# A change to a kernel

A Trainium2 kernel in raw Bass. Each change is traced through the code before it is run; then its result is given, and at the end why.

## The inputs

From the reference program:

~~~python
kernel_name = 'mk_xattn_ffn_d2_seqx_r8_d050d2'
~~~

The reference program's inputs, by name, type and shape:

~~~text
x: float32 [16, 128, 128]
ctx_1024: float32 [16, 128, 128]
fside_BxSx4_0: float32 [16, 128, 4]
L0_xattn_Wq: float32 [1024, 128]
L0_xattn_bq: float32 [1024]
L0_xattn_Wk: float32 [1024, 128]
L0_xattn_bk: float32 [1024]
L0_xattn_Wv: float32 [1024, 128]
L0_xattn_bv: float32 [1024]
L0_xattn_Wo: float32 [128, 1024]
L0_xattn_bo: float32 [128]
L0_xattn_Wg: float32 [16, 8]
L0_xattn_bg: float32 [16]
L0_ffn_w1: float32 [512, 128]
L0_ffn_b1: float32 [512]
L0_ffn_w2: float32 [128, 512]
L0_ffn_b2: float32 [128]
L1_xattn_igate_kernel: float32 [384, 8]
L1_xattn_igate_bias: float32 [8]
L1_xattn_fgate_kernel: float32 [384, 8]
L1_xattn_fgate_bias: float32 [8]
L1_ffn_router_w: float32 [128, 16]
L1_ffn_gate_w: float32 [16, 128, 64]
L1_ffn_up_w: float32 [16, 128, 64]
L1_ffn_down_w: float32 [16, 64, 128]
L1_ffn_shared_gate_w: float32 [128, 128]
L1_ffn_shared_up_w: float32 [128, 128]
L1_ffn_shared_down_w: float32 [128, 128]
~~~

## The kernel

This version passes the check below. Parts that the changes do not touch are left out, as marked.

~~~python
from contextlib import ExitStack
import math
import concourse.bass as bass
from concourse import mybir
F32 = mybir.dt.float32
BF16 = mybir.dt.bfloat16
F16 = mybir.dt.float16
ALU = mybir.AluOpType
ACT = mybir.ActivationFunctionType
AX = mybir.AxisListType
P = 128
B = 16
H0 = 16
DK = 64
HD = H0 * DK
CH = HD // P
HG = 4
UN = H0 // HG
NG = 4
SIDES = 2
# ... lines 21 to 43 left out
W_UP = 64.0
G_UP = 4096.0
EXP_LN = "natural_log_exp_and_others"
NSPLIT = 3
def after(eng, sem, value):
    if isinstance(value, int) and value <= 0:
        return
    eng.wait_ge(sem, value)
class Order:
    def __init__(self, sem):
        self.eng, self.sem, self.n = None, sem, 0
# ... lines 55 to 76 left out
def build(nc, T, out, stage):
    ctx = ExitStack()
    with ctx:
        def sb(name, shape, dt=F32, where=ctx):
            return where.enter_context(nc.sbuf_tensor(name, shape, dt))
        x_sb = sb("x_sb", [P, B, P])
# ... lines 83 to 98 left out
        later = dict(
# ... lines 100 to 120 left out
            q_ready=ctx.enter_context(nc.semaphore("ffn_q_ready")),
# ... lines 122 to 149 left out
        else:
            s_out = ctx.enter_context(nc.semaphore("s_out"))
            with nc.Block() as block:
                @block.sync
                def _(sp):
                    sp.dma_start(out.rearrange("b s d -> s b d"), x_sb[:]).then_inc(s_out, 16)
                    sp.wait_ge(s_out, 16)
def attention_phases(nc, T, sb, scope, x_sb, ctx_sb, ctxT2, ident, identb, bnst, mv, rstd, later, steps):
    places = sb("places", [P, B + 1, P + 2 * NG], F32, scope)
# ... lines 159 to 165 stand in the diff
        biasT=sb("biasT", [P, 3 * CH], F32, scope),
        bo_row=sb("bo_row", [P, P], F32, scope),
        beta=places[:, :, 0:P],
        alpha=places[:, :, P:P + NG],
        gamma=places[:, :, P + NG:],
        least2=sb("least2", [P, 1], F32, scope),
        arg=sb("arg", [P, 2, NG, P], F32, scope),
# ... lines 173 to 175 left out
        emb2=sb("emb2", [P, 2, 2, NG, P], F16, scope),
        vx2=sb("vx2", [P, 2, 2, H0, DK + 1], F16, scope),
    )
    with ExitStack() as prep:
        prepare_phase(nc, T, sb, prep, x_sb, ctx_sb, ctxT2, ident, identb, bnst, mv, rstd, steps, **buf)
# ... lines 181 to 192 stand in the diff
    area = sb("area", [P, B, 2], F32, scope)
    repeat = sb("repeat", [P, NG, P], F32, scope)
    kinds = sb("kinds", [P, B, P], F32, scope)
    kind2 = sb("kind2", [P, 2], F32, scope)
# ... lines 197 to 231 left out
    psT = scope.enter_context(nc.psum_tensor("psT", [P, 3, 4, P], F32))
# ... lines 233 to 235 left out
        sem(n) for n in ("x_in", "ctx_in", "wo_in", "box_in", "wgh_in", "bias_in"))
# ... lines 237 to 239 left out
        sem(n) for n in ("lnshift_ready", "xn_dve", "xn_act", "xn_pool"))
    boxes_ready, repeat_ready, kinds_ready, beta_psum, beta_ready, picked_psum, picked_read, sizes_ready = (
        sem(n) for n in ("boxes_ready", "repeat_ready", "kinds_ready", "beta_psum", "beta_ready", "picked_psum", "picked_read", "sizes_ready"))
    tr_psum, hi_ready, lo_ready, wo_ready = sem("tr_psum"), sem("hi_ready"), sem("lo_ready"), sem("wo_ready")
    dist_ready, square_ready, clip_ready, log_ready, frac_ready, wave_ready, emb_hi, bias_psum, biasT_ready, bo_psum = (
        sem(n) for n in ("dist_ready", "square_ready", "clip_ready", "log_ready", "frac_ready", "wave_ready",
                         "emb_hi", "bias_psum", "biasT_ready", "bo_psum"))
    phase_ready, sizes_psum, angle_ready, rounds_ready, spin_ready, spin_floor, spin_hi_ready, spin2_ready = (
        sem(n) for n in ("phase_ready", "sizes_psum", "angle_ready", "rounds_ready", "spin_ready", "spin_floor",
                         "spin_hi_ready", "spin2_ready"))
    wider_ready, wider_psum, mix_read, mix2_ready, mixer_ready, spun_psum, spun_hi_ready, spun_ready, wgp_ready = (
        sem(n) for n in ("wider_ready", "wider_psum", "mix_read", "mix2_ready", "mixer_ready", "spun_psum",
                         "spun_hi_ready", "spun_ready", "wgp_ready"))
    XN_ACT, XN_POOL = 1, 1
    XN_DVE = 4 - XN_ACT - XN_POOL
# ... lines 255 to 260 stand in the diff
        return wT2[:, k, 0, 4 * half:4 * half + 4], wT2[:, k, 1, 4 * half:4 * half + 4], W_UP
    def flat(a):
        return a.rearrange("p g m -> p (g m)")
    picks = psA[:, 0:2].rearrange("p a (x t) -> p (a x) t", t=2)
# ... lines 265 to 273 left out
    with nc.Block() as block:
        @block.sync
        def _(sp):
            sp.dma_start(box[:], T["fside_BxSx4_0"].rearrange("b s c -> s b c")).then_inc(box_in, 16)
            sp.dma_start(x_sb[:], T["x"].rearrange("b s d -> s b d")).then_inc(x_in, 16)
# ... lines 279 to 283 left out
        def _(act):
# ... lines 285 to 289 left out
            nc.scalar.copy(half_of_kinds(0), columns_of_places()).then_inc(kinds_ready, 1)
            def beta_out(t):
                act.wait_ge(beta_psum, t + 1)
                nc.scalar.copy(beta[:, 4 * t:4 * t + 4], psB[:, t]).then_inc(beta_ready, 1)
            beta_out(0)
            act.wait_ge(sizes_psum, 1)
            nc.scalar.activation(angle[:], sizes_bank, ACT.Ln).then_inc(angle_ready, 1)
# ... lines 297 to 304 left out
            def evacuate(n):
                act.wait_ge(tr_psum, n + 1)
                hi, _, up = halves(n)
                nc.scalar.activation(hi, psT[:, n % 3], ACT.Copy, scale=up).then_inc(hi_ready, 1)
            def evacuate_wo(n):
                act.wait_ge(tr_psum, n + 1)
                nc.scalar.activation(woT[:, 4 * n - 56:4 * n - 52], psT[:, n % 3], ACT.Copy,
                                     scale=1.0 / W_UP).then_inc(wo_ready, 1)
# ... lines 313 to 324 left out
            nc.scalar.activation(arg[:], arg[:], ACT.Square).then_inc(square_ready, 1)
            evacuate(3)
            act.wait_ge(clip_ready, 1)
            nc.scalar.activation(arg[:], arg[:], ACT.Ln).then_inc(log_ready, 1)
            act.wait_ge(log_ready, 1)
            nc.scalar.activation(turns[:], arg[:], ACT.Copy, scale=CYCLES).then_inc(log_ready, 1)
            nc.scalar.preload_act_table(ACT.Sin)
            act.wait_ge(lnshift_ready, 1)
            for t in range(4):
                b = 4 * t + 3
                nc.scalar.activation(xn[:, b], x_sb[:, b], ACT.Identity, bias=lnshift[:, b:b + 1],
                                     scale=rstd[:, b:b + 1]).then_inc(xn_act, 1)
            evacuate(4)
            act.wait_ge(rounds_ready, 1)
            nc.scalar.activation(angle[:], rounds[:], ACT.Sin, scale=-TURN).then_inc(spin_ready, 1)
            evacuate(5)
            act.wait_ge(frac_ready, 1)
# ... lines 342 to 354 stand in the diff
        def _(pool):
            g = nc.gpsimd
            order = steps["pool"].on(pool)
            order.add(g.memset(ident[:], 0.0))
# ... lines 359 to 382 left out
            for t in range(4):
                b = 4 * t + 2
                g.tensor_scalar(xn[:, b], x_sb[:, b], mv[:, b, 0:1], rstd[:, b:b + 1],
                                ALU.subtract, ALU.mult).then_inc(xn_pool, 1)
# ... lines 387 to 399 left out
        def _(dve):
# ... lines 401 to 406 left out
            for z in range(SIDES):
                half = slice(z * P // SIDES, (z + 1) * P // SIDES)
# ... lines 409 to 495 left out
            def low_half(n):
                dve.wait_ge(hi_ready, n + 1)
                hi, lo, up = halves(n)
                v.scalar_tensor_tensor(out=lo, in0=psT[:, n % 3], scalar=up, in1=hi, op0=ALU.mult,
                                       op1=ALU.subtract).then_inc(lo_ready, 1)
# ... lines 501 to 508 left out
            v.scalar_tensor_tensor(out=flat(mix2[:]), in0=flat(mix_hi[:]), scalar=less_mix[:, 0:1],
                                   in1=flat(mix[:, 0]), op0=ALU.mult, op1=ALU.add).then_inc(mix2_ready, 1)
# ... lines 511 to 514 left out
            dve.wait_ge(square_ready, 1)
            v.tensor_scalar(arg[:], arg[:], least2[:, 0:1], None, ALU.max).then_inc(clip_ready, 1)
            dve.wait_ge(angle_ready, 2)
            order.then(v.tensor_scalar(rounds[:], turned[:], ROUND, None, ALU.add))
            v.scalar_tensor_tensor(out=rounds[:], in0=rounds[:], scalar=ROUND, in1=turned[:], op0=ALU.subtract,
                                   op1=ALU.subtract).then_inc(rounds_ready, 1)
# ... lines 521 to 525 left out
            v.scalar_tensor_tensor(out=flat(whole[:].rearrange("p b g m -> p (b g) m")),
                                   in0=flat(whole[:].rearrange("p b g m -> p (b g) m")), scalar=ROUND,
                                   in1=flat(turns[:].rearrange("p b g m -> p (b g) m")), op0=ALU.subtract,
                                   op1=ALU.subtract).then_inc(frac_ready, 1)
            for t in range(4):
                for b in range(4 * t, 4 * t + XN_DVE):
                    v.tensor_scalar(xn[:, b], x_sb[:, b], mv[:, b, 0:1], rstd[:, b:b + 1],
                                    ALU.subtract, ALU.mult).then_inc(xn_dve, 1)
            low_half(4)
            dve.wait_ge(spin_ready, 1)
            v.tensor_scalar(angle[:], angle[:], floor[:, 0:1], None, ALU.max).then_inc(spin_floor, 1)
            low_half(5)
            dve.wait_ge(spin_hi_ready, 1)
            v.scalar_tensor_tensor(out=spin2[:], in0=spin_hi[:], scalar=less_spin[:, 0:1], in1=angle[:],
# ... lines 540 to 546 stand in the diff
                    dve.wait_ge(bo_psum, 1)
                    order.add(v.tensor_tensor(bo_row[:], psA[:, 3], bo_in[:], ALU.add))
                dve.wait_ge(spun_hi_ready, c + 1)
                v.scalar_tensor_tensor(out=spun[:, :, 2 * c:2 * c + 2].rearrange("p j h n -> p j (h n)"),
# ... lines 551 to 554 left out
        def _(pe):
# ... lines 556 to 605 left out
            nc.tensor.transpose(psA[:, 3, 0:3 * CH], biases[:], ident[0:3 * CH, 0:3 * CH]).then_inc(bias_psum, 1)
# ... lines 607 to 636 left out
            for c in range(CH):
                mm = nc.tensor.matmul(psA[:, 3], biasT[:, 2 * CH + c:2 * CH + c + 1].to_broadcast([P, P]), woT[:, c],
                                      start=(c == 0), stop=(c == CH - 1))
            mm.then_inc(bo_psum, 1)
# ... lines 641 to 647 stand in the diff
    qT = sb("qT", [P, 2, CH, P], F32, scope)
    kT = sb("kT", [P, 2, CH, P], F32, scope)
    negmax = sb("negmax", [P, UN, HG], BF16, scope)
    prob = sb("prob", [P, 2, PAIR, P], F32, scope)
    gprob = sb("gprob", [P, 2, PAIR, P], F32, scope)
    gprob2 = sb("gprob2", [P, 2, 2, PAIR, P], F16, scope)
    rsum = sb("rsum", [P, 2, HG], F32, scope)
# ... lines 655 to 668 stand in the diff
    qp_psum, q_ready, kp_psum, k_ready, vp_psum, vhi_ready, v_ready = (
        sem(n) for n in ("qp_psum", "q_ready", "kp_psum", "k_ready", "vp_psum", "vhi_ready", "v_ready"))
# ... lines 671 to 678 stand in the diff
                         "geo_frac_ready"))
    wave_ready, emb_hi = sem("geo_wave_ready"), sem("geo_emb_hi")
    max_ready = sem("max_ready")
# ... lines 682 to 685 left out
    def heads(u):
        first = 2 * HG * (u // 2) + u % 2
# ... lines 688 to 692 left out
    def made(b):
        return not (isinstance(b, int) and b >= B)
    def flat(a):
        return a.rearrange("p g m -> p (g m)")
    def pair_flat(a):
        return a.rearrange("p b g m -> p (b g m)")
    with nc.Block() as block:
# ... lines 700 to 716 left out
        def _(pool):
            nc.clear_and_free_semaphores(steps["spent"])
            def gated():
                pool.sem_inc(pool_gate, 1)
            def low_emb(g, par):
                pool.wait_ge(emb_hi, g)
                gated()
                nc.gpsimd.tensor_tensor(emb2[:, par, 1], wave[:, par], emb2[:, par, 0],
                                        ALU.subtract).then_inc(emb_lo_odd if par else emb_lo_even, 2)
            def low_gprob(b, u):
                pool.wait_ge(gphi_ready, UN * b + u + 1)
                gated()
                pair, z = divmod(u, SIDES)
                nc.gpsimd.tensor_tensor(side(gprob2[:, pair, 1], z), side(gprob[:, pair], z),
                                        side(gprob2[:, pair, 0], z), ALU.subtract).then_inc(gplo_ready, 1)
# ... lines 732 to 735 left out
            def distance(g, par):
                after(pool, turns_ready, g - 3)
                after(pool, whole_ready, g - 3)
                after(pool, dist_ready, g - 2)
                gated()
                nc.gpsimd.tensor_copy(place_now[:], places[:, g]).then_inc(place_ready, 1)
                pool.wait_ge(place_ready, g - 1)
                gated()
                for n in range(NG):
                    ins = nc.gpsimd.tensor_scalar(arg[:, par, n], place_now[:, 0:P], place_now[:, P + n:P + n + 1],
                                                  place_now[:, P + NG + n:P + NG + n + 1], ALU.add, ALU.mult)
                ins.then_inc(dist_ready, 1)
            def square(g, par):
# ... lines 749 to 754 stand in the diff
                gated()
                nc.gpsimd.tensor_scalar(turns[:, par], arg[:, par], CYCLES, 0.0, ALU.mult,
                                        ALU.add).then_inc(turns_ready, 1)
            def spin_of(g, par):
                after(pool, geo_psum, UN * (g - 1))
                gated()
# ... lines 761 to 789 stand in the diff
            over_batches(nc.gpsimd, slots)
        @block.tensor
        def _(pe):
            mm_ = nc.tensor.matmul
            def upper(a):
                return a.bitcast(BF16).rearrange("p (n two) -> p n two", two=2)[:, :, 1]
            def rows_of(h):
                return slice(DK * (h % 2), DK * (h % 2) + DK)
# ... lines 798 to 805 left out
            def q_proj(b, half, into):
                transposed_proj(0, xT2, b, half, into, qp_psum)
            def k_proj(b, half, into):
                transposed_proj(1, ctxT2, b, half, into, kp_psum)
            def v_proj(b, half, into):
                for n, (x_part, w_part) in enumerate(((0, 0), (0, 1), (1, 0))):
                    mm = mm_(into[:], ctxT2[:, x_part, b], wT2[:, 2, w_part, 4 * half:4 * half + 4],
                             start=(n == 0), stop=(n == 2))
                mm.then_inc(vp_psum, 1)
            def maxima(par, pair):
                into = psM[pair]
# ... lines 817 to 829 left out
            def less_maxima(b, pair):
                for odd in range(2):
                    pe.wait_ge(negmax_ready, UN * b + 2 * pair + odd + 1)
                    for j in range(HG):
                        mm = mm_(psS[odd][:, j], negmax[:, 2 * pair + odd, j:j + 1].to_broadcast([P, P]), identb[:],
                                 start=False, stop=(j == HG - 1), skip_group_check=True)
                    mm.then_inc(score_psum, 1)
# ... lines 837 to 852 left out
            def pv(par, u):
                v = psV[:].rearrange("p a m -> p (a m)")
                for j, h in enumerate(heads(u)):
                    for p_part, v_part in ((0, 0), (0, 1), (1, 0)):
                        mm = mm_(v[:, j * (DK + 1):(j + 1) * (DK + 1)], gprob2[:, u // 2, p_part, HG * (u % 2) + j],
                                 vx2[:, par, v_part, h], start=(j == 0 and p_part + v_part == 0),
                                 stop=(j == HG - 1 and p_part == 1), skip_group_check=True)
                mm.then_inc(pv_psum, 1)
            def att_turn(par, half, into):
                for j in range(4):
                    c = 4 * half + j
                    mm = nc.tensor.transpose(into[:, j], att[:, par, 2 * c:2 * c + 2], ident[:])
# ... lines 865 to 871 stand in the diff
            def wait_pv(b, u):
                pe.wait_ge(v_ready, 2 * b + u // 2 + 1)
                pe.wait_ge(gplo_ready, UN * b + 2 * (u // 2) + 2)
                after(pe, att_ready, UN * b + u)
            q_proj(0, 0, aux[2])
            k_proj(0, 0, aux[0])
            q_proj(0, 1, first_q1)
            k_proj(0, 1, first_k1)
            pe.wait_ge(q_ready, 1)
            pe.wait_ge(k_ready, 1)
            maxima(0, 0)
# ... lines 883 to 966 stand in the diff
            def q_out(b, par, half, frm):
                act.wait_ge(qp_psum, 2 * b + half + 1)
                for j in range(4):
                    c = 4 * half + j
                    ins = nc.scalar.activation(qT[:, par, c], frm[:, j], ACT.Identity, bias=biasT[:, c:c + 1])
                ins.then_inc(q_ready, 1)
            def v_hi(b, par, half):
# ... lines 974 to 985 stand in the diff
                after(act, pv_psum, UN * (b - 1) + 2 * pair + 2)
                nc.scalar.copy(side(gprob2[:, pair, 0], z), side(gprob[:, pair], z)).then_inc(gphi_ready, 1)
            def logs(g, par):
                act.wait_ge(clip_ready, g - 1)
                nc.scalar.activation(arg[:, par], arg[:, par], ACT.Ln).then_inc(log_ready, 1)
            def waves(g, par):
                act.wait_ge(frac_ready, g - 1)
                after(act, emb_lo_odd if par else emb_lo_even, g - 1 if par else g - 2)
                nc.scalar.activation(wave[:, par], whole[:, par], ACT.Sin, scale=-TURN).then_inc(wave_ready, 1)
            def high_emb(g, par):
                after(act, wave_ready, g - 1)
                after(act, geo_psum, UN * (g - 1))
                nc.scalar.copy(emb2[:, par, 0], wave[:, par]).then_inc(emb_hi, 1)
            q_out(0, 0, 0, aux[2])
            q_out(0, 0, 1, first_q1)
            def exponentials(b, u):
                act.wait_ge(score_psum, UN * b + u + 1)
                after(act, gprob_ready, UN * (b - 1) + 2 * (u // 2) + 2)
                nc.scalar.activation(prob[:, u // 2, HG * (u % 2):HG * (u % 2) + HG], psS[u % 2][:], ACT.Exp,
                                     scale=DK ** -0.5 / W_UP ** 2).then_inc(prob_ready, 1)
            def slots(b, par, quarter):
# ... lines 1007 to 1047 stand in the diff
            attT_out(B - 1, 1, aux[0])
        @block.vector
        def _(dve):
            v = nc.vector
            def neg_max(b, u):
                dve.wait_ge(max_psum, UN * b + u + 1)
                after(dve, score_psum, UN * (b - 1) + u + 1)
                v.tensor_reduce(negmax[:, u], psM[u // 2][u % 2][:], AX.X, ALU.max, negate=True).then_inc(negmax_ready, 1)
            def weigh(b, u):
                pair, z = divmod(u, SIDES)
                dve.wait_ge(prob_ready, UN * b + 2 * pair + 2)
                dve.wait_ge(geo_psum, UN * b + u + 1)
                after(dve, gplo_ready, UN * (b - 1) + u + 1)
                v.scalar_tensor_tensor(out=side(gprob[:, pair], z), in0=psG[z][:], scalar=1e-6 * G_UP,
                                       in1=side(prob[:, pair], z), op0=ALU.max, op1=ALU.mult).then_inc(gprob_ready, 1)
            def normalise(b, par, u):
                dve.wait_ge(pv_psum, UN * b + u + 1)
                got = psV[:].rearrange("p a m -> p (a m)")[:, 0:HG * (DK + 1)].rearrange("p (h e) -> p h e", h=HG)
                v.reciprocal(rsum[:, u % 2], got[:, :, DK]).then_inc(rsum_ready, 1)
                dve.wait_ge(rsum_ready, UN * b + u + 1)
                after(dve, attT_psum, 2 * b - 2)
                v.tensor_tensor(unit(att[:, par], u), got[:, :, 0:DK],
                                rsum[:, u % 2].unsqueeze(2).to_broadcast([P, HG, DK]),
                                ALU.mult).then_inc(att_ready, 1)
            def k_out(b, par, half, frm):
                dve.wait_ge(kp_psum, 2 * b + half + 1)
                bk = biasT[:, CH + 4 * half:CH + 4 * half + 4].unsqueeze(2).to_broadcast([P, 4, P])
                v.tensor_tensor(kT[:, par, 4 * half:4 * half + 4], frm[:], bk, ALU.add).then_inc(k_ready, 1)
# ... lines 1076 to 1094 stand in the diff
                v.tensor_scalar(flat(whole[:, par]), flat(arg[:, par]), CYCLES, ROUND, ALU.mult,
                                ALU.add).then_inc(whole_ready, 1)
            def fraction(g, par):
                dve.wait_ge(whole_ready, g - 1)
                dve.wait_ge(turns_ready, g - 1)
                v.scalar_tensor_tensor(out=flat(whole[:, par]), in0=flat(whole[:, par]), scalar=ROUND,
                                       in1=flat(turns[:, par]), op0=ALU.subtract,
                                       op1=ALU.subtract).then_inc(frac_ready, 1)
            k_out(0, 0, 0, aux[0])
            neg_max(0, 0)
            neg_max(0, 1)
# ... lines 1106 to 1155 stand in the diff
def quantise_weights(nc, dve, order, later, stage):
    v = nc.vector
    w1, w2, ws, wr = later["w1"], later["w2"], later["ws"], later["wr"]
    if stage == 0:
# ... lines 1160 to 1169 left out
    if stage == 2:
# ... lines 1171 to 1174 left out
        for w, q in ((w1, later["q1"]), (w2, later["q2"])):
            v.tensor_scalar(q[:], w[:], 127.0, None, ALU.min).then_inc(later["q_ready"], 1)
# ... lines 1177 to 1187 left out
def layernorm_all(v, steps, count, order, dve, first, bnst, mv, rstd, eps=LN_EPS):
# ... lines 1189 to 1196 left out
def dve_normalises(v, steps, t, xn, x_sb, mv, rstd):
    for b in range(4 * t, 4 * t + 4 - ACT_XN):
        v.tensor_scalar(xn[:, b], x_sb[:, b], mv[:, b, 0:1], rstd[:, b:b + 1],
                        ALU.subtract, ALU.mult).then_inc(steps["dve_xn"], 1)
# ... lines 1201 to 1210 left out
def stack_part(eng, dest, halves, place, part, sem, chunks=range(GH1)):
# ... lines 1212 to 1216 left out
def ffn_phase(nc, T, sb, scope, x_sb, ctx_sb, ctxT2, ident, identb, bnst, mv, rstd, steps, later, ahead):
# ... lines 1218 to 1220 left out
    def sem(name):
        return scope.enter_context(nc.semaphore(name))
    q1, q2, b1, b2, ws, q_ready = (later[k] for k in ("q1", "q2", "b1", "b2", "ws", "q_ready"))
# ... lines 1224 to 1239 left out
    psT = [scope.enter_context(nc.psum_tensor(f"psFT{i}", [P, TG, P], F32)) for i in range(2)]
# ... lines 1241 to 1246 left out
        sem(n) for n in ("ffn_top_ready", "ffn_top_psum", "ffn_inv_ready", "ffn_qT_psum", "ffn_qT_ready",
                         "ffn_back_psum"))
    xT_psum, xf_ready, xq_ready, h_psum, hid_ready, sc1_ready = (
        sem(n) for n in ("ffn_xT_psum", "ffn_xf_ready", "ffn_xq_ready", "ffn_h_psum", "ffn_hid_ready",
                         "ffn_sc1_ready"))
    hr_ready, hq_ready, y_psum, sc2_ready, y_done = (
        sem(n) for n in ("ffn_hr_ready", "ffn_hq_ready", "ffn_y_psum", "ffn_sc2_ready", "ffn_y_done"))
    with nc.Block() as block:
# ... lines 1255 to 1282 left out
        def _(act):
# ... lines 1284 to 1286 left out
            nc.scalar.copy(q1T[:], psW[:, :, 0:P]).then_inc(qT_ready, 1)
            act_normalises(nc, act, steps, 1, xn, x_sb, rstd)
            act.wait_ge(qT_psum, 2)
            nc.scalar.copy(q2T[:], psW[:, :, 0:P]).then_inc(qT_ready, 1)
# ... lines 1291 to 1317 left out
            for raw, hi, _ in expert_halves(later):
                nc.scalar.activation(hi, raw, ACT.Copy, scale=W_UP).then_inc(later["moe_hi"], 1)
            nc.scalar.copy(ahead["v2"][:, 0, :, :, 0:HW1], ctx_sb[:].rearrange("p b (h e) -> p b h e", h=H1))
        @block.vector
        def _(dve):
# ... lines 1323 to 1347 left out
            for t in range(NT):
                dve.wait_ge(xf_ready, t + 1)
                order.then(v.tensor_scalar(xf[:, t % 2], xf[:, t % 2], 255.0, ROUND, ALU.min, ALU.add))
                v.tensor_scalar(xq[:, TG * t:TG * t + TG].rearrange("p b d -> p (b d)"), xf[:, t % 2], ROUND,
                                None, ALU.subtract).then_inc(xq_ready, 1)
# ... lines 1353 to 1365 left out
            def whole(t):
                order.sync()
                dve.wait_ge(hr_ready, sum(BY_ACT[:t + 1]))
                v.tensor_scalar(hq[:, t], hid[:, t], ROUND, 255.0, ALU.subtract, ALU.min).then_inc(hq_ready, 1)
# ... lines 1370 to 1394 left out
        def _(pe):
            mm_ = nc.tensor.matmul
# ... lines 1397 to 1400 left out
            for k, q in enumerate((q1, q2)):
                pe.wait_ge(q_ready, k + 1)
# ... lines 1403 to 1445 left out
def mlstm_phase(nc, T, sb, scope, x_sb, ctx_sb, ctxT2, ident, identb, bnst, mv, rstd, steps, later, ahead):
# ... lines 1447 to 1452 left out
    def sem(name):
        return scope.enter_context(nc.semaphore(name))
# ... lines 1455 to 1479 left out
    square = sb("square", [P, 2, H1, HW1], F32, scope)
# ... lines 1481 to 1489 left out
    with ExitStack() as prep, nc.Block() as block:
        psT = [prep.enter_context(nc.psum_tensor(f"psMT{i}", [P, 4, P], F32)) for i in range(2)]
# ... lines 1492 to 1529 left out
        def _(act):
# ... lines 1531 to 1534 left out
            for t in range(4):
                act.wait_ge(qT_psum, t + 1)
                nc.scalar.copy(qT2[:, 0, 4 * t:4 * t + 4], psT[t % 2][:]).then_inc(qhi_ready, 1)
# ... lines 1538 to 1540 left out
            nc.scalar.activation(soft[:], soft[:], ACT.Exp, scale=-1.0).then_inc(soft_ready, 1)
            act.wait_ge(soft_ready, 1)
            nc.scalar.activation(soft[:], soft[:], ACT.Ln, bias=1.0).then_inc(soft_ready, 1)
# ... lines 1544 to 1552 left out
        def _(dve):
# ... lines 1554 to 1558 left out
            v.scalar_tensor_tensor(out=gk2[:, 1], in0=flat_gk, scalar=W_UP, in1=gk2[:, 0], op0=ALU.mult,
                                   op1=ALU.subtract).then_inc(gk_ready, 1)
# ... lines 1561 to 1567 left out
            for t in range(4):
                dve.wait_ge(qhi_ready, t + 1)
                v.tensor_tensor(qT2[:, 1, 4 * t:4 * t + 4], psT[t % 2][:], qT2[:, 0, 4 * t:4 * t + 4],
                                ALU.subtract).then_inc(qlo_ready, 1)
# ... lines 1572 to 1585 left out
            v.tensor_tensor(gain[:], psF[:, 0], csum[:], ALU.subtract).then_inc(gain_ready, 1)
# ... lines 1587 to 1596 left out
        def _(pe):
            mm_ = nc.tensor.matmul
# ... lines 1599 to 1626 left out
    with ExitStack() as loop, nc.Block() as block:
# ... lines 1628 to 1635 left out
        def flat(a):
            return a.rearrange("p j n -> p (j n)")
        @block.gpsimd
        def _(pool):
# ... lines 1640 to 1642 left out
            for b in range(B):
                for g in range(G):
                    pool.wait_ge(chi_ready, G * b + g + 1)
                    nc.gpsimd.tensor_tensor(cmat2[:, b % 3, 1, g], cmat[:, b % 2, g], cmat2[:, b % 3, 0, g],
                                            ALU.subtract).then_inc(clo_ready, 1)
            for t in range(4):
                bs = slice(4 * t, 4 * t + 4)
                pool.wait_ge(y_ready, t + 1)
                nc.gpsimd.tensor_tensor(x_sb[:, bs], x_sb[:, bs], xn[:, bs], ALU.add).then_inc(x_ready, 1)
        @block.tensor
        def _(pe):
            mm_ = nc.tensor.matmul
# ... lines 1655 to 1700 left out
        def _(act):
            def decays(b):
                for g in range(G):
# ... lines 1704 to 1706 left out
                    nc.scalar.activation(decay[:, g], psA[n % RING][:], ACT.Exp).then_inc(d_ready, 1)
            def high(b, g):
                act.wait_ge(c_ready, G * b + g + 1)
                after(act, n_psum, b - 2)
                nc.scalar.copy(cmat2[:, b % 3, 0, g], cmat[:, b % 2, g]).then_inc(chi_ready, 1)
# ... lines 1712 to 1725 left out
        def _(dve):
            v = nc.vector
            def weigh(b, g):
                n = G * b + g
                dve.wait_ge(d_ready, n + 1)
                dve.wait_ge(s_psum, n + 1)
                after(dve, clo_ready, n - 2 * G + 1)
                v.scalar_tensor_tensor(out=flat(cmat[:, b % 2, g]), in0=flat(psS[n % RING][:]), scalar=HW1 ** -0.5,
                                       in1=flat(decay[:, g]), op0=ALU.mult, op1=ALU.mult).then_inc(c_ready, 1)
# ... lines 1735 to 1792 left out
def moe_phase(nc, sb, scope, x_sb, ident, identb, bnst, mv, rstd, steps, later, out):
# ... lines 1794 to 1801 left out
    def sem(name):
        return scope.enter_context(nc.semaphore(name))
# ... lines 1804 to 1807 left out
    xT2 = sb("xTe2", [P, 2, B, P], F16, scope)
# ... lines 1809 to 1828 left out
        sem(n) for n in ("moe_xT_psum", "moe_xhi_ready", "moe_xlo_ready", "moe_r_psum",
                         "moe_shifted", "moe_exp_ready"))
    coef_ready, coef_psum, coefT_ready = sem("moe_coef_ready"), sem("moe_coef_psum"), sem("moe_coefT_ready")
    sh_read, sh_made, sh_hi, sh_lo = (sem(n) for n in ("moe_sh_read", "moe_sh_made", "moe_sh_hi", "moe_sh_lo"))
    gu_psum, g_ready, prod_ready, c_psum, inter_ready, hi_ready, lo_ready, down_done, y_ready, stored = (
        sem(n) for n in ("moe_gu_psum", "moe_g_ready", "moe_prod_ready", "moe_c_psum", "moe_inter_ready",
                         "moe_hi_ready", "moe_lo_ready", "moe_down_done", "moe_y_ready", "moe_stored"))
# ... lines 1836 to 1842 left out
    def flat(a):
        return a.rearrange("p b d -> p (b d)")
    with nc.Block() as block:
# ... lines 1846 to 1994 left out
        def _(pe):
            mm_ = nc.tensor.matmul
# ... lines 1997 to 2103 left out
~~~

## The check

Each version is built for the chip and then run in the instruction-level simulator with its race detector on. The run must end, and the outputs must be finite and agree with the reference within bounds. A version can fail by a data race, a semaphore race, a deadlock, NaN or inf, wrong values, a read of memory that it has not written, or a refusal by the build. The simulator fills memory that was never written with NaN and refuses most reads of bytes that still belong to an earlier tile.

## Change 1, to the kernel above

~~~diff
--- before.py
+++ after.py
@@ -159,7 +159,7 @@
     buf = dict(
         xT2=sb("xT2", [P, 2, B, P], F16, scope),
         wT2=sb("wT2", [P, 3, 2, CH, P], F16, scope),
-        woT=sb("woT", [P, CH, P], F32, scope),
+        woT2=sb("woT2", [P, 2, CH, P], F16, scope),
         kron2=sb("kron2", [P, 2, H0, GN], F16, scope),
         spin=sb("spin", [P, B, P], F16, scope),
         spun=sb("spun", [P, QUARTERS, H0, P // SIDES], F16, scope),
@@ -181,12 +181,13 @@
     with ExitStack() as loop:
         attention_loop(nc, T, sb, loop, x_sb, ctxT2, identb, ident, bnst, mv, later, steps, places, **buf)
 def prepare_phase(nc, T, sb, scope, x_sb, ctx_sb, ctxT2, ident, identb, bnst, mv, rstd, steps,
-                  xT2, wT2, woT, kron2, spin, spun, biasT, bo_row, beta, alpha, gamma, least2,
+                  xT2, wT2, woT2, kron2, spin, spun, biasT, bo_row, beta, alpha, gamma, least2,
                   arg, turns, whole, wave, emb2, vx2):
     def sem(name):
         steps["spent"].append(nc.alloc_semaphore(name=name))
         return steps["spent"][-1]
     raw = sb("raw", [P, 4, CH, P], F32, scope)
+    woT = sb("woT", [P, CH, P], F32, scope)
     xn = sb("xn", [P, B, P], F32, scope)
     box = sb("box", [P, B, 4], F32, scope)
     place = sb("place", [P, B, 4], F32, scope)
@@ -255,6 +256,8 @@
     def halves(n):
         if n < 4:
             return ctxT2[:, 0, 4 * n:4 * n + 4], ctxT2[:, 1, 4 * n:4 * n + 4], 1.0
+        if n >= 14:
+            return woT2[:, 0, 4 * n - 56:4 * n - 52], woT2[:, 1, 4 * n - 56:4 * n - 52], W_UP
         if 8 <= n < 12:
             return xT2[:, 0, 4 * n - 32:4 * n - 28], xT2[:, 1, 4 * n - 32:4 * n - 28], 1.0
         k, half = divmod(n - 4, 2) if n < 8 else (2, n - 12)
@@ -342,13 +345,14 @@
             nc.scalar.activation(wave[:], whole[:], ACT.Sin, scale=-TURN).then_inc(wave_ready, 1)
             act.wait_ge(spin_floor, 1)
             nc.scalar.copy(spin_hi[:], angle[:]).then_inc(spin_hi_ready, 1)
-            nc.scalar.preload_act_table(ACT.Exp)
+            nc.scalar.preload_act_table_set(EXP_LN)
             act.wait_ge(wave_ready, 1)
             nc.scalar.copy(emb2[:, 0, 0], wave[:, 0]).then_inc(emb_hi, 1)
             for n in range(6, 14):
                 evacuate(n)
-            evacuate_wo(14)
-            evacuate_wo(15)
+            for n in (14, 15):
+                evacuate(n)
+                evacuate_wo(n)
             for c in range(CH):
                 spun_high(c)
         @block.gpsimd
@@ -540,7 +544,7 @@
                                    op0=ALU.mult, op1=ALU.add).then_inc(spin2_ready, 1)
             dve.wait_ge(bias_psum, 1)
             v.tensor_scalar(biasT[:], psA[:, 3, 0:3 * CH], W_UP, None, ALU.mult).then_inc(biasT_ready, 1)
-            for n in range(6, 14):
+            for n in range(6, 16):
                 low_half(n)
             for c in range(CH):
                 if c == 4:
@@ -641,7 +645,7 @@
             for c in range(4, CH):
                 spun_product(c)
 def attention_loop(nc, T, sb, scope, x_sb, ctxT2, identb, ident, bnst, mv, later, steps, places,
-                   xT2, wT2, woT, kron2, spin, spun, biasT, bo_row, beta, alpha, gamma, least2,
+                   xT2, wT2, woT2, kron2, spin, spun, biasT, bo_row, beta, alpha, gamma, least2,
                    arg, turns, whole, wave, emb2, vx2):
     def sem(name):
         return scope.enter_context(nc.semaphore(name))
@@ -655,14 +659,15 @@
     att = sb("att", [P, 2, H0, DK], F32, scope)
     spin_now = sb("spin_now", [P, 2, P], F16, scope)
     place_now = sb("place_now", [P, P + 2 * NG], F32, scope)
-    attT = sb("attT", [P, CH, P], F32, scope)
+    attT2 = sb("attT2", [P, 2, CH, P], F16, scope)
     def bank(name):
         return scope.enter_context(nc.psum_tensor(name, [P, HG, P], F32))
     psV = bank("psV")
     psG = [scope.enter_context(nc.psum_tensor(f"psG{z}", [P, PAIR, P // SIDES], F32)) for z in range(SIDES)]
     psS = [bank("psS0"), bank("psS1")]
     aux = [bank("aux0"), bank("aux1"), bank("aux2")]
-    psM = [[aux[0], aux[1]], [aux[2], aux[1]]]
+    psM = [[aux[2], aux[1]], [aux[0], aux[1]]]
+    psP = [aux[2], aux[1]]
     first_q1, first_k1 = (psG[z][:].rearrange("p a m -> p (a m)").rearrange("p (j m) -> p j m", m=P) for z in range(SIDES))
     psO = aux[0][:, 0]
     pool_gate = sem("pool_gate")
@@ -671,8 +676,8 @@
     max_psum, negmax_ready, score_psum, prob_ready, geo_psum, gprob_ready, gphi_ready, gplo_ready = (
         sem(n) for n in ("max_psum", "negmax_ready", "score_psum", "prob_ready", "geo_psum", "gprob_ready",
                          "gphi_ready", "gplo_ready"))
-    pv_psum, rsum_ready, att_ready, attT_psum, attT_ready, op_psum, x1_ready, stat_ready = (
-        sem(n) for n in ("pv_psum", "rsum_ready", "att_ready", "attT_psum", "attT_ready", "op_psum",
+    pv_psum, rsum_ready, att_ready, attT_psum, attT_hi, attT_lo, op_psum, x1_ready, stat_ready = (
+        sem(n) for n in ("pv_psum", "rsum_ready", "att_ready", "attT_psum", "attT_hi", "attT_lo", "op_psum",
                          "x1_ready", "stat_ready"))
     dist_ready, square_ready, clip_ready, log_ready, turns_ready, whole_ready, frac_ready = (
         sem(n) for n in ("geo_dist_ready", "geo_square_ready", "geo_clip_ready", "geo_log_ready", "geo_turns_ready", "geo_whole_ready",
@@ -749,6 +754,11 @@
                 pool.wait_ge(dist_ready, g - 1)
                 gated()
                 nc.gpsimd.tensor_tensor(arg[:, par], arg[:, par], arg[:, par], ALU.mult).then_inc(square_ready, 1)
+            def clip(g, par):
+                pool.wait_ge(square_ready, g - 1)
+                gated()
+                nc.gpsimd.tensor_scalar(flat(arg[:, par]), flat(arg[:, par]), least2[:, 0:1], 0.0, ALU.max,
+                                        ALU.add).then_inc(clip_ready, 1)
             def log_cycles(g, par):
                 pool.wait_ge(log_ready, g - 1)
                 after(pool, frac_ready, g - 3)
@@ -761,29 +771,34 @@
                 nc.gpsimd.tensor_copy(spin_now[:, par], spin[:, g]).then_inc(spin_ready, 1)
             spin_of(0, 0)
             def slots(b, par, quarter):
-                if par == 0 and made(b + 2):
+                even, odd = par == 0 and made(b + 2), par == 1 and made(b + 1)
+                if even:
                     if known(b, 0):
                         distance(b + 2, 0)
+                    square(b + 2, 0)
+                if par == 0:
+                    low_emb(b + 1, 1)
+                if even:
                     distance(b + 3, 1)
-                    square(b + 2, 0)
-                elif par == 1 and made(b + 1):
+                if odd:
                     log_cycles(b + 1, 0)
-                    if made(b + 3):
-                        distance(b + 3, 0)
-                if par == 0 and made(b + 2):
-                    square(b + 3, 1)
                 low_gprob(b, 0)
+                if odd and made(b + 3):
+                    distance(b + 3, 0)
                 low_gprob(b, 1)
                 if not known(b, B - 1):
                     spin_of(b + 1, 1 - par)
-                if par == 0:
-                    low_emb(b + 1, 1)
-                elif made(b + 1):
+                if odd:
                     log_cycles(b + 2, 1)
+                if even:
+                    square(b + 3, 1)
+                    clip(b + 2, 0)
+                if odd:
+                    low_emb(b + 1, 0)
+                if even:
+                    clip(b + 3, 1)
                 low_gprob(b, 2)
                 low_gprob(b, 3)
-                if par == 1 and made(b + 1):
-                    low_emb(b + 1, 0)
                 if known(b, 0):
                     for t in range(4):
                         add_bias(t)
@@ -865,7 +880,9 @@
                 mm.then_inc(attT_psum, 1)
             def out_part(into, chunks):
                 for c in chunks:
-                    mm = mm_(into, attT[:, c], woT[:, c], start=(c == 0), stop=(c == CH - 1))
+                    for a_part, w_part in ((0, 0), (0, 1), (1, 0)):
+                        mm = mm_(into, attT2[:, a_part, c], woT2[:, w_part, c], start=(c == 0 and a_part + w_part == 0),
+                                 stop=(c == CH - 1 and a_part == 1))
                 return mm
             def out_proj():
                 out_part(psO, range(CH)).then_inc(op_psum, 1)
@@ -883,84 +900,79 @@
             def slots(b, par, quarter):
                 first, last = known(b, 0), known(b, B - 1)
                 nxt = 1 - par
+                pe.wait_ge(q_ready, 2 * b + 2)
+                if first:
+                    pe.wait_ge(negmax_ready, 1)
+                v_proj(b, 0, psP[0])
                 after(pe, prob_ready, UN * b)
                 scores(par, 0)
-                pe.wait_ge(q_ready, 2 * b + 2)
                 pe.wait_ge(k_ready, 2 * b + 2)
                 if first:
                     pe.wait_ge(negmax_ready, 2)
+                after(pe, x1_ready, b - 1)
                 maxima(par, 1)
-                less_maxima(b, 0)
-                if not last:
-                    after(pe, x1_ready, b - 1)
-                    k_proj(b + 1, 0, aux[0])
-                if not first:
-                    wait_pv(b - 1, 2)
-                    pv(nxt, 2)
-                if not last:
-                    pe.wait_ge(negmax_ready, UN * b + 3)
-                    q_proj(b + 1, 0, aux[2])
                 after(pe, emb_lo_odd if par else emb_lo_even, b + 1 if par else b)
                 after(pe, gprob_ready, UN * b)
                 pe.wait_ge(spin_ready, b + 1)
                 geometry(b, par, quarter, 0)
+                less_maxima(b, 0)
+                if not last:
+                    pe.wait_ge(negmax_ready, UN * b + 3)
+                    k_proj(b + 1, 0, aux[0])
+                pe.wait_ge(negmax_ready, UN * b + 4)
+                v_proj(b, 1, psP[1])
+                if not last:
+                    pe.wait_ge(v_ready, 2 * b + 1)
+                    q_proj(b + 1, 0, aux[2])
+                if not first:
+                    wait_pv(b - 1, 2)
+                    pv(nxt, 2)
+                    if not last:
+                        pe.wait_ge(k_ready, 2 * (b + 1) + 1)
+                    att_turn(nxt, 0, aux[0])
                 pe.wait_ge(prob_ready, UN * b + 2)
                 scores(par, 1)
-                if not last:
-                    pe.wait_ge(k_ready, 2 * (b + 1) + 1)
-                else:
-                    pe.wait_ge(x1_ready, b - 1)
-                v_proj(b, 0, aux[0])
                 if not first:
                     wait_pv(b - 1, 3)
                     pv(nxt, 3)
-                    pe.wait_ge(negmax_ready, UN * b + 4)
-                    att_turn(nxt, 0, aux[1])
+                less_maxima(b, 1)
                 if not last:
                     pe.wait_ge(q_ready, 2 * (b + 1) + 1)
-                else:
-                    pe.wait_ge(negmax_ready, UN * b + 3)
-                v_proj(b, 1, aux[2])
-                less_maxima(b, 1)
-                if not last:
-                    pe.wait_ge(v_ready, 2 * b + 1)
-                    after(pe, attT_ready, 2 * b - 1)
+                    pe.wait_ge(k_ready, 2 * (b + 1) + 1)
+                    pe.wait_ge(v_ready, 2 * b + 2)
                     maxima(nxt, 0)
                 pe.wait_ge(gprob_ready, UN * b + 2)
                 geometry(b, par, quarter, 1)
+                if not first:
+                    pe.wait_ge(att_ready, UN * b)
+                    pe.wait_ge(attT_lo, 2 * b - 1)
+                    att_turn(nxt, 1, aux[0])
+                if not last:
+                    pe.wait_ge(negmax_ready, UN * (b + 1) + 1)
+                    q_proj(b + 1, 1, aux[2])
+                    pe.wait_ge(negmax_ready, UN * (b + 1) + 2)
+                    k_proj(b + 1, 1, aux[1])
                 wait_pv(b, 0)
                 pv(par, 0)
-                if not last:
-                    pe.wait_ge(v_ready, 2 * b + 2)
-                    q_proj(b + 1, 1, aux[2])
                 if not first:
-                    pe.wait_ge(att_ready, UN * b)
-                    if not last:
-                        pe.wait_ge(negmax_ready, UN * (b + 1) + 1)
-                    else:
-                        pe.wait_ge(v_ready, 2 * b + 1)
-                    att_turn(nxt, 1, aux[0])
-                if not last:
-                    pe.wait_ge(negmax_ready, UN * (b + 1) + 2)
-                    k_proj(b + 1, 1, aux[1])
+                    pe.wait_ge(attT_lo, 2 * b)
+                    out_proj()
                 wait_pv(b, 1)
                 pv(par, 1)
-                if not first:
-                    pe.wait_ge(attT_ready, 2 * b)
-                    out_proj()
             over_batches(nc.tensor, slots)
             pe.wait_ge(att_ready, UN * (B - 1) + 2)
+            pe.wait_ge(v_ready, 2 * B)
             att_turn((B - 1) % 2, 0, aux[1])
             wait_pv(B - 1, 2)
             pv((B - 1) % 2, 2)
-            pe.wait_ge(attT_ready, 2 * B - 1)
+            pe.wait_ge(attT_lo, 2 * B - 1)
             out_part(aux[2][:, 0], range(0, CH // 2))
             wait_pv(B - 1, 3)
             pv((B - 1) % 2, 3)
             pe.wait_ge(att_ready, UN * B)
             pe.wait_ge(x1_ready, B - 1)
             att_turn((B - 1) % 2, 1, aux[0])
-            pe.wait_ge(attT_ready, 2 * B)
+            pe.wait_ge(attT_lo, 2 * B)
             out_part(aux[2][:, 0], range(CH // 2, CH)).then_inc(op_psum, 1)
         @block.scalar
         def _(act):
@@ -974,12 +986,12 @@
                 act.wait_ge(vp_psum, 2 * b + half + 1)
                 after(act, pv_psum, UN * (b - 1))
                 nc.scalar.copy(vx2[:, par, 0, 8 * half:8 * half + 8, 0:DK],
-                               aux[2 * half][:].rearrange("p a m -> p (a m)").rearrange("p (h e) -> p h e", e=DK)
+                               psP[half][:].rearrange("p a m -> p (a m)").rearrange("p (h e) -> p h e", e=DK)
                                ).then_inc(vhi_ready, 1)
             def attT_out(b, half, frm):
                 act.wait_ge(attT_psum, 2 * b + half + 1)
                 after(act, op_psum, b)
-                nc.scalar.copy(attT[:, 4 * half:4 * half + 4], frm[:]).then_inc(attT_ready, 1)
+                nc.scalar.copy(attT2[:, 0, 4 * half:4 * half + 4], frm[:]).then_inc(attT_hi, 1)
             def gprob_hi(b, u):
                 pair, z = divmod(u, SIDES)
                 act.wait_ge(gprob_ready, UN * b + u + 1)
@@ -1007,41 +1019,38 @@
                 first, last = known(b, 0), known(b, B - 1)
                 logs_here = par == 0 and made(b + 2)
                 waves_here = par == 1 and made(b + 1)
+                v_hi(b, par, 0)
                 exponentials(b, 0)
+                if par == 0:
+                    high_emb(b + 1, 1)
                 exponentials(b, 1)
+                v_hi(b, par, 1)
+                gprob_hi(b, 0)
                 if not last:
                     q_out(b + 1, 1 - par, 0, aux[2])
-                gprob_hi(b, 0)
-                v_hi(b, par, 0)
+                if not first:
+                    attT_out(b - 1, 0, aux[0])
+                exponentials(b, 2)
                 gprob_hi(b, 1)
-                if not first:
-                    attT_out(b - 1, 0, aux[1])
-                v_hi(b, par, 1)
-                exponentials(b, 2)
                 exponentials(b, 3)
-                if logs_here:
-                    nc.scalar.preload_act_table(ACT.Ln)
-                if par == 0:
-                    high_emb(b + 1, 1)
-                if waves_here:
-                    nc.scalar.preload_act_table(ACT.Sin)
                 if not first:
                     attT_out(b - 1, 1, aux[0])
                 if waves_here:
+                    nc.scalar.preload_act_table(ACT.Sin)
                     waves(b + 1, 0)
-                if logs_here:
-                    logs(b + 2, 0)
-                gprob_hi(b, 2)
-                gprob_hi(b, 3)
                 if not last:
                     q_out(b + 1, 1 - par, 1, aux[2])
                 if logs_here:
-                    logs(b + 3, 1)
-                    nc.scalar.preload_act_table(ACT.Exp)
+                    logs(b + 2, 0)
                 if waves_here:
                     high_emb(b + 1, 0)
+                gprob_hi(b, 2)
+                if waves_here:
                     waves(b + 2, 1)
-                    nc.scalar.preload_act_table(ACT.Exp)
+                    nc.scalar.preload_act_table_set(EXP_LN)
+                if logs_here:
+                    logs(b + 3, 1)
+                gprob_hi(b, 3)
             over_batches(nc.scalar, slots)
             nc.scalar.preload_act_table(ACT.Sqrt)
             attT_out(B - 1, 0, aux[1])
@@ -1076,19 +1085,20 @@
             def v_lo(b, par, half):
                 dve.wait_ge(vhi_ready, 2 * b + half + 1)
                 v.tensor_tensor(vx2[:, par, 1, 8 * half:8 * half + 8, 0:DK],
-                                aux[2 * half][:].rearrange("p a m -> p (a m)").rearrange("p (h e) -> p h e", e=DK),
+                                psP[half][:].rearrange("p a m -> p (a m)").rearrange("p (h e) -> p h e", e=DK),
                                 vx2[:, par, 0, 8 * half:8 * half + 8, 0:DK], ALU.subtract).then_inc(v_ready, 1)
+            def attT_low(b, half, frm):
+                dve.wait_ge(attT_hi, 2 * b + half + 1)
+                v.tensor_tensor(attT2[:, 1, 4 * half:4 * half + 4], frm[:], attT2[:, 0, 4 * half:4 * half + 4],
+                                ALU.subtract).then_inc(attT_lo, 1)
             def residual(b, frm=psO):
                 dve.wait_ge(op_psum, b + 1)
                 dve.wait_ge(x_biased, 4)
-                v.tensor_tensor(x_sb[:, b], x_sb[:, b], frm, ALU.add).then_inc(x1_ready, 1)
+                v.scalar_tensor_tensor(out=x_sb[:, b], in0=frm, scalar=W_UP ** -2, in1=x_sb[:, b], op0=ALU.mult,
+                                       op1=ALU.add).then_inc(x1_ready, 1)
                 dve.wait_ge(x1_ready, b + 1)
                 v.bn_stats(bnst[:, b], x_sb[:, b]).then_inc(stat_ready, 1)
                 v.tensor_reduce(later["rowmax"][:, b], x_sb[:, b], AX.X, ALU.max).then_inc(max_ready, 1)
-            def clip(g, par):
-                dve.wait_ge(square_ready, g - 1)
-                v.tensor_scalar(flat(arg[:, par]), flat(arg[:, par]), least2[:, 0:1], None,
-                                ALU.max).then_inc(clip_ready, 1)
             def whole_cycles(g, par):
                 dve.wait_ge(log_ready, g - 1)
                 after(dve, wave_ready, g - 3)
@@ -1106,50 +1116,51 @@
             k_out(0, 0, 1, first_k1)
             def slots(b, par, quarter):
                 first, last = known(b, 0), known(b, B - 1)
-                clips_here = par == 0 and made(b + 2)
                 turns_here = par == 1 and made(b + 1)
-                neg_max(b, 2)
                 if turns_here:
                     whole_cycles(b + 1, 0)
+                neg_max(b, 2)
                 neg_max(b, 3)
-                if not first:
-                    normalise(b - 1, 1 - par, 2)
+                v_lo(b, par, 0)
                 if not last:
                     k_out(b + 1, 1 - par, 0, aux[0])
                 weigh(b, 0)
-                weigh(b, 1)
-                if clips_here:
-                    clip(b + 2, 0)
                 if turns_here:
                     fraction(b + 1, 0)
-                    whole_cycles(b + 2, 1)
-                v_lo(b, par, 0)
+                if not first:
+                    normalise(b - 1, 1 - par, 2)
+                v_lo(b, par, 1)
+                weigh(b, 1)
                 if not first:
                     normalise(b - 1, 1 - par, 3)
-                v_lo(b, par, 1)
+                    attT_low(b - 1, 0, aux[0])
                 if not last:
                     neg_max(b + 1, 0)
                     neg_max(b + 1, 1)
+                if turns_here:
+                    whole_cycles(b + 2, 1)
+                if not first:
+                    attT_low(b - 1, 1, aux[0])
+                weigh(b, 2)
                 normalise(b, par, 0)
-                weigh(b, 2)
-                weigh(b, 3)
+                if not last:
+                    k_out(b + 1, 1 - par, 1, aux[1])
                 if turns_here:
                     fraction(b + 2, 1)
-                if not last:
-                    k_out(b + 1, 1 - par, 1, aux[1])
-                if clips_here:
-                    clip(b + 3, 1)
                 if known(b, B - 2):
                     quantise_weights(nc, dve, steps["dve"].on(dve), later, 0)
                 if not first:
                     residual(b - 1)
+                weigh(b, 3)
                 normalise(b, par, 1)
                 if known(b, B - 2):
                     quantise_weights(nc, dve, steps["dve"].on(dve), later, 1)
                     quantise_weights(nc, dve, steps["dve"].on(dve), later, 2)
             over_batches(nc.vector, slots)
+            attT_low(B - 1, 0, aux[1])
             for u in (2, 3):
                 normalise(B - 1, (B - 1) % 2, u)
+            attT_low(B - 1, 1, aux[0])
             dve.wait_ge(stat_ready, B - 1)
             aggregate(v, steps["dve"].on(dve), mv, bnst, range(B - 1))
             residual(B - 1, aux[2][:, 0])
~~~

### Trace

1. Hunks in order.
   - `buf`: `woT` becomes `woT2` [P,2,8,128] F16. `woT` F32 moves into the prepare scope.
   - `halves`: n >= 14 maps to `woT2` with W_UP.
   - ACT in prepare: the EXP_LN set is preloaded; `evacuate(n)` precedes `evacuate_wo(n)` for 14, 15. DVE: `low_half` runs 6..15.
   - Loop buffers: `attT` becomes `attT2` F16. `psM` becomes [[aux2,aux1],[aux0,aux1]], and `psP` is [aux2,aux1]. Semaphore `attT_ready` splits into `attT_hi` and `attT_lo`.
   - Pool: `clip` arrives from DVE, and the slots are reordered.
   - PE: `out_part` becomes three F16 products, the slot is reordered, and the tail waits change.
   - ACT: the slot is reordered, `v_hi` uses `psP`, and `attT_out` writes the high half.
   - DVE: `attT_low` is new, `residual` scales by W_UP**-2, and the slot is reordered.

2. Scale and types. Before, `woT` was wo/64 and att was 64·v. Now `attT2` holds 64·v in hi and lo, and `woT2` holds 64·wo, since `low_half` computes `psT*up - hi`. The product is 4096 times too large, and `scalar=W_UP ** -2` removes that. `bo_row` still uses the F32 `woT` at 1/W_UP against `biasT` at W_UP. The omitted lo·lo term is tiny. `residual` has one PSUM input (`frm`) and one SBUF input, so it is legal by the Trainium skill's PSUM page. `attT_low` has the operand kinds of `v_lo`. The scales agree.

3. Space. `woT2` is 2·8·128·2 = 4096 B, the size of the old `woT`, and `attT2` matches `attT` likewise. Only prepare grows, by 4096 B; its total cannot be formed from the printed lines. The loop PSUM is psV, two psG, two psS and three aux, eight banks as before.

4. Prepare: do 14 and 15 work? `evacuate(14)` waits `tr_psum` 15, writes `woT2[:,0,0:4]` and raises `hi_ready` to 15. `low_half(14)` waits for 15, reads bank 14%3 = 2 and writes `woT2[:,1,0:4]`. ACT already took transposes 14 and 15 before `spun_high(0)`, so DVE reaching them before its `spun_hi_ready` loop adds no cycle with that loop. The PE waits are left out.
   Could `evacuate_wo(14)` collide? After `hi_ready` reaches 15, ACT reads psT bank 2 while DVE may read the same bank. Nothing orders these two. Both are reads, so no data depends on their order; but the Trainium skill's PSUM page warns that ScalarE-read with VectorE-read on one bank and quadrant raises a collision on silicon. Whether this check reports a read pair is not shown. It stays open as a risk.

5. Aux banks, b = 0. The preamble puts q half 0 in aux2, k half 0 in aux0 and the second halves in psG. `maxima(0,0)` writes aux2 and aux1 after `q_ready` 1 and `k_ready` 1, so aux2 has been read. In slot 0, `v_proj(0,0,aux2)` waits `negmax_ready` 1, which is the read of aux2. `maxima(0,1)` writes aux0 and aux1 after `negmax_ready` 2 and `k_ready` 2. `geometry` takes psG after `q_ready` 2 and `k_ready` 2. All are free.

6. Aux banks, b = 5.
   - aux2: `q_proj(5,1)` is read by `q_ready` 12, then `v_proj(5,0)`. It is read by `v_lo`, `v_ready` 11, then `q_proj(6,0)`; `q_ready` 13, then `maxima(6,0)`; `negmax_ready` 25, then `q_proj(6,1)`.
   - aux1: `k_ready` 12, then `maxima(5,1)`; `negmax_ready` 24, then `v_proj(5,1)`; `v_ready` 12, then `maxima(6,0)`; `negmax_ready` 26, then `k_proj(6,1)`.
   - aux0: `x1_ready` 4 covers residual(3), then `maxima(5,1)`; `negmax_ready` 23, then `k_proj(6,0)`; `k_ready` 13, then `att_turn` half 0 of batch 4; `attT_lo` 9, then half 1; `attT_lo` 10, then `out_proj`.
   ACT and DVE reads of v and attT are chained by `vhi_ready` and `attT_hi`, so those banks have no overlapping readers.

7. Last slot, b = 15, and tail. No projections follow, so `att_turn(14,0,aux0)` relies on `negmax_ready` 64, which exceeds the 63 that frees aux0. The tail's aux1 is guarded by `v_ready` 32 and aux2 by the same count. aux0 is guarded by `x1_ready` 15. `out_part` starts only at c = 0 with parts (0,0) and stops at c = 7 on the third product, so the split group accumulates properly. `residual(15)` waits `op_psum` 16. These close.

8. Is `attT2` overwritten early? `attT_out(b)` waits `op_psum` b, the product of batch b-1. `attT_low` waits `attT_hi` 2b+half+1, so it inherits that. PE waits `attT_lo` 2b before multiplying batch b-1, and low implies high. It closes.

9. Deadlock, middle slot b. PE issues v0, scores, maxima 1, geometry 0 and less_maxima 0, using counts from slot b-1. DVE takes neg_max 2 and 3, v_lo 0 and k_out 0. ACT takes v_hi 0, exp 0, exp 1 and v_hi 1, the last needing only `negmax_ready` 4b+4. `weigh(b,0)` needs `prob_ready` 4b+2, which is met. `pv(b-1,2)` needs `gplo_ready` 4b, from the Pool tail of slot b-1. `normalise(b-1,2)` then lets `pv(b-1,3)` go.
   `attT_low(b-1,0)` needs ACT's `attT_out`, placed after `gprob_hi(b,0)` and `q_out`; both are satisfied. `neg_max(b+1,0)` needs `maxima(nxt,0)`, whose `v_ready` 2b+2 precedes on DVE. `attT_low(b-1,1)` needs the turn after geometry 1, which needs `gprob_ready` 4b+2, already issued. DVE's `normalise(b,0)` stands before `k_out(b+1,1)`; PE issues that `k_proj` before `pv(b,0)` and needs only `negmax_ready`. No cycle appears.

10. Geometry on Pool. Slot 0: distance(2) gives `dist_ready` 1, square(2) waits 1, and distance(3) waits `dist_ready` 1. square(3) waits 2, clip(2) waits `square_ready` 1, clip(3) waits 2. ACT's logs(2) and logs(3) wait `clip_ready` 1 and 2. `clip` uses a pointer scalar and an immediate on SBUF, touching no PSUM, and `least2` was filled in the earlier phase's scope.
    Can clip and ACT block each other? clip(3) precedes low_gprob 2, and ACT's logs(3) follows gprob_hi 2; clip needs nothing from gprob_hi 2. In an even slot low_emb(b+1,1) needs ACT's high_emb after exp 0, and exp 0 needs no Pool work of this slot. Clear.

11. Odd slot 1. log_cycles(2) waits `log_ready` 1; distance(4) waits `turns_ready` 1 and `whole_ready` 1, the latter first on DVE. fraction(2) gives `frac_ready` 1, waves(2) goes, high_emb(2) waits `wave_ready` 1 and `geo_psum` 4, and low_emb(2) waits `emb_hi` 2, since high_emb(1) ran in slot 0. waves(3) needs `emb_lo_odd` 2, given in slot 0. fraction(3) waits `turns_ready` 2, from log_cycles(3) before Pool's low_emb(2). In slot 13, `made(16)` is false, so distance(16) is skipped; slots 14 and 15 add no geometry except spin_of, high_emb and low_emb for 15. The counts end evenly.

12. Other neighbours. `weigh(b,3)` after `residual` needs `out_proj`, which PE issues before `pv(b,1)`. Writes to psV wait `att_ready` counts. Tables: Sin is loaded in odd slots and EXP_LN afterwards, before the next Exp or Ln; the Trainium skill's ScalarE page says the named set holds both.

13. Weighing. The aux0 chain through `attT_lo` is the riskiest new reuse, closed by `pe.wait_ge(attT_lo, 2 * b - 1)` before the second turn. The one open point is the pair of reads of psT by `evacuate_wo` and `low_half`, a possible bank conflict. Prepare's extra 4 KiB is unseen. The forecast is that the version passes, with a race as the alternative.

Verdict before the run: it passes the check (chance of passing: 72 in 100).

### Result

The version failed with a data race.

~~~text
PsumBankConflict: PSUM bank conflict (core 0): DVE READ(psT) and the earlier Activation READ(psT) both use PSUM bank 2, partitions 0-31, and nothing orders them: the earlier instruction is Activation instruction #38 and engine DVE is only synchronized with Activation instructions through #37.
Prior Instruction I-136 : ACT Activation wait:S[tr_psum]>=15 out=[dt.float32@woT_set:[[1024, 128], [1, 512]]] in=[dt.float32@psT_set+1024:[[1536, 128], [1, 512]], 0, 0.015625, 0] func=ActivationFunctionType.Copy  update:S[wo_ready]++1
Current Instruction I-385 : DVE TensorScalarPtr wait:S[hi_ready]>=15 out=[dt.float16@woT2_set+1024:[[2048, 128], [1, 512]]] in=[dt.float32@psT_set+1024:[[1536, 128], [1, 512]], 64, dt.float16@woT2_set:[[2048, 128], [1, 512]]] op0=AluOpType.mult reverse0=False op1=AluOpType.subtract reverse1=False apply_transpose=False is_tensor_scalar_addr=False is_scalar_tensor_tensor=True is_tensor_tensor_scan=False negate_second_output=False  update:S[lo_ready]++1
~~~

## Trying a fix

Step 4 found this: I-136 is `evacuate_wo(14)`, I-385 is `low_half(14)`, both reading `psT` bank 2; `hi_ready` 15 covers Activation only through #37. The F32 copy must precede the increment that releases DVE, for 14 and 15 alike; swapping the calls needs no new wait.

~~~diff
--- before.py
+++ after.py
@@ -352,6 +352,6 @@
                 evacuate(n)
             for n in (14, 15):
+                evacuate_wo(n)
                 evacuate(n)
-                evacuate_wo(n)
             for c in range(CH):
                 spun_high(c)
~~~

`hi_ready` n + 1 now comes from the second Activation read of each bank, so `low_half(n)` follows both. Counts stay the same, and both copies wait for the same `tr_psum`, so no cycle is added. The remaining risk is a hidden fault: a left-out PE wait that reuses `psT` on `wo_ready` alone, or the reordered loop, which the failed run never proved. The loop's printed bank chains close, so a pass is likelier. Chance of passing: 80 in 100.

The patched version passed the check.

The run confirms that the swap orders the pairs for both n = 14 and n = 15, and that neither a left-out PE wait nor the reordered loop hid a fault that this check reports; the patched version was not run on a chip. The patch cures the fault and keeps the whole change. The statement that the F32 copy must precede the increment was too strict: a wait by ACT for `lo_ready` n + 1 before `evacuate_wo(n)` would order the same pair the other way. No other printed place needs mending.

## Why change 1 failed

The rule that decides the case stands in the message and on the PSUM page that step 4 cites: accesses of two engines to one bank and quadrant must be ordered, read against read included. There a colliding ScalarE and VectorE read pair raises `PSUM_COLLISION` and mostly returns wrong data.

Before the change `halves` had no case for n >= 14 and DVE ran `low_half` only to 13, so ACT was the only printed reader of transposes 14 and 15.

The trace in hindsight. Step 4 found the exact pair and then discounted it: "Both are reads, so no data depends on their order". It cited the warning that a read pair collides, yet left it "open as a risk" because it was "not shown" whether the check reports such a pair. That both are reads is true, but the inference drawn from it is false: on the cited page's terms a colliding read mostly gets wrong values, so the finding should have carried the verdict. The printed evidence was enough: `low_half` waits only for `hi_ready`, which `evacuate(n)` raises before `evacuate_wo(n)` reads the bank, and `evacuate_wo` itself increments only `wo_ready`.

Step 13 called the aux0 chain "the riskiest new reuse" and forecast a pass while the psT pair stood open. The trace named no second fault, and the pass of the patched version agrees with its conclusion that the aux banks and the slot order close.

To carry over. When a change makes two engines access one PSUM bank in the same quadrant, check that every access of one engine is ordered against every access of the other. An access of the first engine that comes after the increment which the second engine waits on is not covered by that wait, and needs an order of its own, for example a wait for the second engine or a place ahead of the increment. Treat an unordered ScalarE and VectorE read pair on one bank and quadrant as a fault, not as harmless.
